# A change to a kernel

A Trainium2 kernel in raw Bass. Each change is traced through the code before it is run; then its result is given, and at the end why.

## The inputs

From the reference program:

~~~python
kernel_name = 'mk_decoder_preln_d1_seqx_r4_3c2e36'
~~~

The reference program's inputs, by name, type and shape:

~~~text
x: float32 [8, 256, 512]
ctx_2048: float32 [8, 256, 512]
mask_BxSx4224_bf0: bool [8, 256, 1056]
L0_attn_w_qkv: float32 [512, 1536]
L0_attn_w_out: float32 [512, 512]
L0_xattn_wq: float32 [512, 512]
L0_xattn_wk: float32 [512, 512]
L0_xattn_wv: float32 [512, 512]
L0_xattn_wo: float32 [512, 512]
L0_ffn_wg: float32 [512, 8]
L0_ffn_W: float32 [8, 512, 512]
L0_ffn_b: float32 [8, 512]
~~~

## The kernel

This version passes the check below. Parts that the changes do not touch are left out, as marked.

~~~python
import math
from contextlib import ExitStack
import concourse.bass as bass
from concourse import mybir
F32 = mybir.dt.float32
F32R = mybir.dt.float32r
BF16 = mybir.dt.bfloat16
F16 = mybir.dt.float16
I32 = mybir.dt.int32
U32 = mybir.dt.uint32
ALU = mybir.AluOpType
ACT = mybir.ActivationFunctionType
AX = mybir.AxisListType
P = 128
B, S, D = 8, 256, 512
DC = D // P
TB = S // P
NT = B * TB
H, HD = 16, 32
HG = P // HD
G = H // HG
E = 8
STAGED = 3
# ... lines 24 to 28 left out
    return bass.AP(tensor=ap.tensor, offset=ap.offset + offset, ap=[list(ap.ap[0])] + dims)
def wait(engine, semaphore, value):
    if not isinstance(value, int) or value > 0:
        engine.wait_ge(semaphore, value)
# ... lines 33 to 35 left out
def three_pass(pe_matmul, out, lhs, rhs, first=True, last=True, before_low=None):
# ... lines 37 to 49 left out
def self_attention(nc, ident, x, w_qkv, w_out, x1, xin, xr, xn, x1_out, x1_last_out, stage, stage_in, next_weights,
                   ctx, ctx_t, experts):
    scale = float(HD) ** -0.5
    LN_UNIT = 15.0 * math.log(2.0)
    NPROB, NPT = HG, 2 * HG
    with ExitStack() as cx:
        sb = lambda n, s, d=F32: cx.enter_context(nc.sbuf_tensor(n, s, d))
        ps = lambda n, s: cx.enter_context(nc.psum_tensor(n, s, F32))
        sem = lambda n: cx.enter_context(nc.semaphore(n))
# ... lines 59 to 84 left out
        consts, tick, tick_sp, tick_pool = sem("a_consts"), sem("a_tick"), sem("a_tick_sp"), sem("a_tick_pool")
# ... lines 86 to 89 left out
        job_done, job_hi, job_ev = sem("a_job_done"), sem("a_job_hi"), sem("a_job_ev")
# ... lines 91 to 99 left out
        SLOTS = {0: ["q2"], 1: ["k2"], 2: ["q3"], 3: ["k3"], 4: ["u0"], 5: ["u1"], 6: ["w0"], 7: ["w1"], 8: ["X0", "X1"],
                 10: ["y0"], 11: ["y1"], 12: ["q0"], 13: ["k0"], 14: ["q1"], 15: ["k1"]}
        NEXT, LATE = ("X0", "X1", "q0", "k0", "q1", "k1"), ("y0", "y1")
        ORDER = [j for s in sorted(SLOTS) for j in SLOTS[s]]
        PROLOGUE = [j for j in ORDER if j in NEXT]
        JOBS, HI_JOBS = len(ORDER), len(ORDER) - len(LATE)
        BANK = {j: i % 3 if i < JOBS - 1 else 1 for i, j in enumerate(ORDER)}
        HI_LAG, LO_LAG, DMA_LAG, RINV_LAG, WIDE_LAG, AV_LAG, R_LAG, ON_LAG, OT_HI_LAG, OT_LAG = 1, 2, 2, 2, 3, 7, 7, 8, 9, 10
        LO_JOB_LAG, PARTS_LAG = 1, {"u": 2, "w": 4}
        PASSES = ((0, 0), (1, 0), (0, 1), (1, 1), (2, 0))
# ... lines 110 to 152 left out
        def number(j, n):
            return [i for i in ORDER if has(i, n)].index(j)
# ... lines 155 to 160 left out
        def hi_at(j, n):
            if isinstance(n, int) and n < 0:
                return PROLOGUE.index(j)
            order = [i for i in ORDER if has(i, n) and i not in LATE]
# ... lines 165 to 167 left out
        def last_in_bank(j, n):
            first = isinstance(n, int) and n < 0
            here = PROLOGUE if first else [i for i in ORDER if has(i, n)]
            before = [i for i in here[:here.index(j)] if BANK[i] == BANK[j]]
# ... lines 172 to 179 left out
        def jobs_before(slot, lag, n):
            before = slot - lag
# ... lines 182 to 279 left out
        def _(pool):
# ... lines 281 to 291 left out
            def v_lower_parts(j, n):
                i, half, before = int(j[1]), v_half(j), v_at(j, n)
# ... lines 294 to 313 left out
            def slot(n, h):
# ... lines 315 to 327 left out
                if g is not None:
                    before = groups_before(h, WIDE_LAG, n)
# ... lines 330 to 363 left out
        CONSTS = 5
        @block.scalar
        def _(act):
# ... lines 367 to 377 left out
            def evac(j, n):
                last = n if j in NEXT else n - 1
# ... lines 380 to 393 left out
            def slot(n, h):
                e = head_at(h, 0, n)
                if e is not None:
                    g, j = divmod(e, HG)
                    act.wait_ge(shift_done, n * H + h + 1)
                    for q, cols in ((0, slice(0, P)), (1, slice(P, 3 * P))):
                        a = nc.scalar.activation(prob[:, e % NPROB, cols], prob[:, e % NPROB, cols], ACT.Exp, scale=-1.0,
                                                 bias=shift[:, e, q:q + 1], accum_out=rsum[:, g, q, j:j + 1])
# ... lines 402 to 424 left out
                if g is not None:
                    before = groups_before(h, R_LAG, n)
# ... lines 427 to 438 left out
        def _(pe):
            def job(j, n):
# ... lines 441 to 453 left out
                if last_in_bank(j, n):
                    pe.wait_ge(job_ev, job_at(*last_in_bank(j, n)) + 1)
# ... lines 456 to 458 left out
                elif crossed(j, n):
                    kind, i = crossed(j, n)[0], int(crossed(j, n)[1])
                    toks = slice(i * P, (i + 1) * P)
                    wait_next_split(pe, 3 * DC if kind == "v" else "qk".index(kind) * DC + i + 1)
# ... lines 463 to 487 left out
            def scores(g, n):
                pe.wait_ge(job_ev, job_at(f"k{g}", n - 1 if f"k{g}" in NEXT else n) + 1)
                wait(pe, mx_done, n * H + g * HG)
                pe.sem_inc(tick_pe, 1)
                products = ((0, 0), (0, 1), (1, 0))
# ... lines 493 to 501 left out
            def values(g, h, n):
                before, of = groups_before(h, AV_LAG, n), n if h >= AV_LAG else n - 1
                first_use = {0: "u1", G // 2: "w1"}.get(g)
                if first_use:
                    pe.wait_ge(v_mid_done, v_at(first_use, of) + 1)
                wait(pe, on_done, before)
                for j in range(HG):
                    pe.wait_ge(pt_in[j], before * 16 + 16)
                pe.sem_inc(tick_pe, 1)
                last = PASSES[-1]
                for a, z in PASSES:
                    if first_use and a == 2:
                        pe.wait_ge(v_done, v_at(first_use, of) + 1)
                    for k, seen, blocks in ((0, slice(0, S), slice(0, 2)), (1, slice(P, S), slice(2, 3))):
                        for j in range(HG):
                            at = (g * HG + j) * HD
                            m = nc.tensor.matmul(o_ps[j * HD:(j + 1) * HD, 0, seen], v_part[a][:, k, at:at + HD],
                                                 pt[:, (g * HG + j) % NPT, 3 * z + blocks.start:3 * z + blocks.stop, :]
                                                 .rearrange("p b s -> p (b s)"),
                                                 start=(a, z, k) == (0, 0, 0), stop=(a, z, k) == (*last, 1))
                m.then_inc(av_done, 1)
                pe.wait_ge(wide_done, before + 1)
                for q in range(TB):
                    m = nc.tensor.matmul(o_ps[:, 1, q * P:(q + 1) * P],
                                         rinv_wide[g % 2][:, q, :, :].rearrange("p j d -> p (j d)"), ident[:],
                                         start=True, stop=True)
                m.then_inc(r_done, 1)
            pe.wait_ge(consts, CONSTS)
# ... lines 530 to 550 left out
        def _(dve):
            def norm_stats(k, t):
                if t == 0:
# ... lines 554 to 557 left out
                    dve.sem_inc(tick, 1)
                nc.vector.bn_stats(stats[:, t, :], xin[:, t, :]).then_inc(ln_dve, 1)
            def norm_sums(k):
                for t in range(TB):
                    dve.wait_ge(ln_dve, k * 5 + 1 + t)
                    dve.sem_inc(tick, 1)
                    nc.vector.bn_aggr(mv[:, t, :], stats[:, t, :]).then_inc(ln_dve, 1)
                dve.wait_ge(ln_dve, k * 5 + 4)
                nc.vector.tensor_scalar(veps[:], mv[:, :, 1], EPS, None, ALU.add).then_inc(ln_dve, 1)
            def norm_apply(k, t):
                dve.wait_ge(ln_rstd, k + 1)
                nc.vector.tensor_scalar(xn[:, t, :], xin[:, t, :], mv[:, t, 0:1], rstd[:, t:t + 1],
                                        ALU.subtract, ALU.mult).then_inc(xn_ready, 1)
            def split_lo(piece):
                dve.wait_ge(w_split_hi, PIECES.index(piece) + 1)
                hi, lo, src = w_piece(piece)
                nc.vector.tensor_tensor(lo, src, hi.bitcast(F32), ALU.subtract).then_inc(w_split, 1)
            def evac(j, n):
                if j in LATE:
# ... lines 577 to 579 left out
                    nc.vector.tensor_tensor(rows, bank(j)[:, :], rows, ALU.add).then_inc(job_ev, 1)
                    return
                dve.wait_ge(job_hi, hi_at(j, n) + 1)
                if j[0] in "uw" and not crossed(j, n):
                    wait(dve, v_done, v_at(j, n) - 3)
                hi, lo, src = parts_of(j, n)
                hi = hi.bitcast(F32) if hi.dtype == F32R else hi
                nc.vector.tensor_tensor(lo, src, hi, ALU.subtract).then_inc(job_ev, 1)
# ... lines 588 to 592 left out
            dve.wait_ge(consts, CONSTS)
# ... lines 594 to 597 left out
            def slot(n, h):
                s = head_at(h, 0, n)
                if s is not None:
                    dve.wait_ge(s_done, n * H + (s // HG + 1) * HG)
                    wait(dve, p_done, n * H + h - NPROB + 1)
                    dve.sem_inc(tick, 1)
                    for q, cols in ((0, slice(0, P)), (1, slice(P, 3 * P))):
                        m = nc.vector.tensor_tensor_reduce(
                            out=prob[:, s % NPROB, cols], in0=s_ps[s % HG][:, q, 0:P * (q + 1)],
                            in1=mask[:, P * (1 - q):], scale=-scale, scalar=BIG, op0=ALU.add, op1=ALU.min,
                            accum_out=nmax[:, s, q:q + 1])
# ... lines 609 to 620 left out
                if g is not None:
                    dve.wait_ge(rs_done, groups_before(h, ON_LAG, n) + 1)
                    nc.vector.tensor_tensor(o_sb[g % 2][:], o_ps[:, 0, :], o_sb[g % 2][:], ALU.mult).then_inc(on_done, 1)
                g = group_at(h, RINV_LAG, n)
                if g is not None:
                    before = groups_before(h, RINV_LAG, n)
                    dve.wait_ge(ex_done, before * HG + HG)
# ... lines 628 to 650 left out
class Routing:
# ... lines 652 to 654 left out
    def __init__(self, nc, cx):
        sb = lambda n, s, d=F32: cx.enter_context(nc.sbuf_tensor("r_" + n, s, d))
        sem = lambda n: cx.enter_context(nc.semaphore("r_" + n))
        self.table = nc.dram_tensor("slots", [self.ROWS, 2], I32).ap()
        self.logits = sb("logits", [P, TB, E])
# ... lines 660 to 663 left out
        self.before, self.ones = sb("before", [P, P], BF16), sb("ones", [P, P], BF16)
# ... lines 665 to 669 left out
        self.consts, self.token_done, self.entries_in = sem("consts"), sem("token_done"), sem("entries_in")
# ... lines 671 to 673 left out
    CONSTS = 8
    def constants(self, nc, pool):
        nc.gpsimd.memset(self.before[:], 1.0).then_inc(self.consts, 1)
        nc.gpsimd.memset(self.ones[:], 1.0).then_inc(self.consts, 1)
        nc.gpsimd.iota(self.rank_i[:], pattern=[[-1, E]], base=E, channel_multiplier=0).then_inc(self.consts, 1)
        nc.gpsimd.iota(self.next_i[:], pattern=[[self.SLOTS_OF, E]], base=0, channel_multiplier=0).then_inc(self.consts, 1)
        nc.gpsimd.iota(self.entry[:, :, 0], pattern=[[P, TB]], base=0, channel_multiplier=1).then_inc(self.token_done, 1)
        pool.wait_ge(self.consts, 4)
        pool.wait_ge(self.token_done, 1)
        nc.gpsimd.tensor_copy(self.rank[:], self.rank_i[:]).then_inc(self.consts, 1)
        nc.gpsimd.tensor_copy(self.next[:], self.next_i[:]).then_inc(self.consts, 1)
        nc.gpsimd.tensor_copy(self.token[:], self.entry[:, :, 0]).then_inc(self.consts, 1)
        nc.gpsimd.affine_select(out=self.before[:], in_=self.before[:], compare_op=ALU.is_gt, fill=0.0, base=0,
                                pattern=[[1, P]], channel_multiplier=-1).then_inc(self.consts, 1)
    def choose(self, nc, dve, n):
        done = n * self.STEPS
        over_e = lambda t: free_ap(t, 0, [[1, TB], [0, E]])
        nc.vector.tensor_reduce(self.lmax[:], self.logits[:], AX.X, ALU.max).then_inc(self.step, 1)
        dve.wait_ge(self.step, done + 1)
        nc.vector.tensor_tensor(self.diff[:], self.logits[:], over_e(self.lmax[:]), ALU.subtract).then_inc(self.diff_done, 1)
        nc.vector.tensor_tensor(self.eq[:], self.logits[:], over_e(self.lmax[:]), ALU.is_equal).then_inc(self.step, 1)
# ... lines 695 to 701 left out
    def gates(self, nc, dve, n):
        dve.wait_ge(self.ex_done, n + 1)
        nc.vector.tensor_reduce(self.gsum[:], self.ex[:], AX.X, ALU.add).then_inc(self.gsum_done, 1)
# ... lines 705 to 720 left out
    def place_tokens(self, nc, dve, n):
        done = n * self.STEPS
        dve.wait_ge(self.ranks_done, n + 1)
        nc.vector.tensor_tensor(self.place[:], self.ranks_ps[:, 0:TB, :], free_ap(self.next[:], 0, [[0, TB], [1, E]]),
                                ALU.add).then_inc(self.step, 1)
        dve.wait_ge(self.step, done + 5)
        nc.vector.tensor_tensor(self.place[:], self.place[:], self.onehot[:], ALU.mult).then_inc(self.step, 1)
        nc.vector.tensor_tensor(self.next[:], self.next[:], self.ranks_ps[:, TB, :], ALU.add).then_inc(self.step, 1)
        dve.wait_ge(self.step, done + 7)
        nc.vector.tensor_reduce(self.slot[:], self.place[:], AX.X, ALU.add).then_inc(self.step, 1)
# ... lines 731 to 733 left out
    def store_entries(self, nc, pool, tick, n):
        pool.wait_ge(self.gate_done, n + 1)
        pool.wait_ge(self.slot_done, n + 1)
        pool.sem_inc(tick, 1)
# ... lines 738 to 740 left out
    def next_tokens(self, nc, pool, tick, n):
        pool.wait_ge(self.entries_in, (n + 1) * 16 * TB)
        pool.sem_inc(tick, 1)
        nc.gpsimd.tensor_scalar(self.token[:], self.token[:], float(S), None, ALU.add).then_inc(self.consts, 1)
        pool.wait_ge(self.consts, n + self.CONSTS + 1)
        pool.sem_inc(tick, 1)
        nc.gpsimd.tensor_copy(self.entry[:, :, 0], self.token[:]).then_inc(self.token_done, 1)
class Blocks:
    COUNT = NT + E - 1
    AHEAD, LOOK = 4, 3
    RX = 6
    KNOWN = -(-((B - 1) * S - E * (P - 1)) // P)
    REST = COUNT + LOOK - KNOWN
    CONSTS = 9
    def __init__(self, nc, cx, x2n, stage):
        sb = lambda n, s, d=F32: cx.enter_context(nc.sbuf_tensor("k_" + n, s, d))
        sem = lambda n: cx.enter_context(nc.semaphore("k_" + n))
        self.x2n, self.stage = x2n, stage
        columns = self.COUNT + self.LOOK
# ... lines 760 to 762 left out
        self.first_i, self.first = sb("first_i", [P, E], I32), sb("first", [P, E])
        self.number, self.over = sb("number", [P, E]), sb("over", [P, E, NT])
        self.blocks, self.cum, self.end = sb("blocks", [P, E]), sb("cum", [P, E, E]), sb("end", [P, E])
# ... lines 766 to 771 left out
        self.consts, self.step = sem("consts"), sem("step")
# ... lines 773 to 776 left out
    def constants(self, nc, pool):
        columns = self.COUNT + self.LOOK
        nc.gpsimd.memset(self.upto[:], 1.0).then_inc(self.consts, 1)
        nc.gpsimd.memset(self.reach[:], 0.0).then_inc(self.consts, 1)
        nc.gpsimd.iota(self.full_i[:], pattern=[[P, NT]], base=0, channel_multiplier=0).then_inc(self.consts, 1)
        nc.gpsimd.iota(self.block_i[:], pattern=[[1, columns]], base=0, channel_multiplier=0).then_inc(self.consts, 1)
        nc.gpsimd.iota(self.first_i[:], pattern=[[Routing.SLOTS_OF, E]], base=0, channel_multiplier=0)\
            .then_inc(self.consts, 1)
        pool.wait_ge(self.consts, 5)
        nc.gpsimd.affine_select(out=self.upto[:], in_=self.upto[:], compare_op=ALU.is_ge, fill=0.0, base=0,
                                pattern=[[1, E], [-1, E]], channel_multiplier=0).then_inc(self.consts, 1)
        nc.gpsimd.tensor_copy(self.full[:], self.full_i[:]).then_inc(self.consts, 1)
        nc.gpsimd.tensor_copy(self.block_no[:], self.block_i[:]).then_inc(self.consts, 1)
        nc.gpsimd.tensor_copy(self.first[:], self.first_i[:]).then_inc(self.consts, 1)
# ... lines 791 to 818 left out
    def known_blocks(self, nc, dve, routing):
        then = lambda instruction: self.then(dve, instruction)
        dve.wait_ge(self.consts, self.CONSTS)
# ... lines 822 to 845 left out
    def entries(self, sp, table, i, k):
# ... lines 847 to 852 left out
        sp.dma_start(place, table[bass.ds(row, P), :]).then_inc(self.tab_in[k % self.RX], 16)
    def rows(self, k, columns):
        place, part = divmod(k % self.RX, self.RX // STAGED)
# ... lines 856 to 858 left out
    def gather(self, pool, tick, k, batches):
        pool.sem_inc(tick, 1)
# ... lines 861 to 863 left out
    def first_gather(self, nc, pool, tick, experts, k):
# ... lines 865 to 869 left out
        self.gather(pool, tick, k, B - 1)
class ExpertWeights:
    BUFFER = (0, 1, 0, 1, 2, 3, 4, 2)
    def __init__(self, nc, cx, stage, xin, xn):
        sb = lambda n: cx.enter_context(nc.sbuf_tensor(n, [P, DC, E * D], F32R))
        sem = lambda n: cx.enter_context(nc.semaphore("e_" + n))
        self.hi, self.lo = sb("w_hi"), sb("w_lo")
        self.stage, self.rows = [[t[:]] for t in stage], [xin[:], xn[:]]
        self.hi_done, self.split = sem("hi_done"), sem("split")
        self.loaded = [sem(f"in{i}") for i in range(max(self.BUFFER) + 1)]
    def add_stages(self, bias_sb):
        self.stage += [[bias_sb[:, 0:DC * D].rearrange("p (c n) -> p c n", c=DC)], self.rows]
# ... lines 882 to 885 left out
    def parts(self, e):
        parts = self.stage[self.BUFFER[e]]
        size = DC // len(parts)
        return [(part, slice(i * size, (i + 1) * size)) for i, part in enumerate(parts)]
    def load(self, sp, w, e):
        if self.earlier(e):
            self.wait_split(sp, self.earlier(e)[-1])
        for part, chunks in self.parts(e):
            sp.dma_start(part, w[e][chunks.start * P:chunks.stop * P, :].rearrange("(c p) n -> p c n", p=P))\
                .then_inc(self.loaded[self.BUFFER[e]], 16)
    def high(self, nc, act, e):
        loads = sum(len(self.parts(i)) for i in self.earlier(e) + [e])
        act.wait_ge(self.loaded[self.BUFFER[e]], 16 * loads)
        for part, chunks in self.parts(e):
            m = nc.scalar.copy(self.place(e)[0][:, chunks, :], part)
        m.then_inc(self.hi_done, 1)
    def low(self, engine, e, pieces=range(DC)):
# ... lines 903 to 906 left out
        for c in pieces:
            part, chunks = next(p for p in self.parts(e) if c in range(p[1].start, p[1].stop))
            engine.tensor_tensor(lo[:, c, :], part[:, c - chunks.start, :], hi[:, c, :].bitcast(F32), ALU.subtract)\
                .then_inc(self.split, 1)
    def wait_split(self, engine, e):
# ... lines 912 to 918 stand in the diff
    KEYS = 2 * S
    KC = KEYS // P
    with ExitStack() as cx:
        sb = lambda n, s, d=F32: cx.enter_context(nc.sbuf_tensor("b_" + n, s, d))
        sem = lambda n: cx.enter_context(nc.semaphore("b_" + n))
        wo_raw = bias_sb[:, 0:DC * D].rearrange("p (c n) -> p c n", c=DC)
        views = cross_views(experts)
        wt_hi, wt_lo = ({n: views[n][part] for n in CROSS_PLACES} for part in range(2))
# ... lines 927 to 932 stand in the diff
        assert TB * D + DC * S == DC * D
        stats, mv = sb("stats", [P, 2, TB, 6]), sb("mv", [P, 2, TB, 2])
        veps, rstd = sb("veps", [P, 2, TB]), sb("rstd", [P, 2, TB])
        expo = sb("expo", [P, TB])
        smax, nmax, rsum, rinv = sb("smax", [P, TB]), sb("nmax", [P, TB]), sb("rsum", [P, TB]), sb("rinv", [P, TB])
        prob = sb("prob", [P, TB, KEYS])
        flat = prob[:].rearrange("p q k -> p (q k)")
        assert KC == DC and KEYS == D and 2 * S == D
        xt3 = flat.rearrange("p (c n) -> p c n", c=DC)
        unused = flat[:, 0:Routing.ROWS // P * 2].bitcast(I32).rearrange("p (k c) -> p k c", c=2)
        assert Routing.ROWS % P == 0
        ring = [cx.enter_context(nc.psum_tensor(f"b_bank{i}", [P, D], F32)) for i in range(RING)]
        wo_in = sem("wo_in")
        wg_in, x_in, xr_in, c_in, ct_in = (sem(n) for n in ("wg_in", "x_in", "xr_in", "c_in", "ct_in"))
        x2_out, xn3_out = x2n_out
        consts, unused_done, init_in = sem("consts"), sem("unused_done"), sem("init_in")
        tick, tick_pool = sem("tick"), sem("tick_pool")
        ln_dve, ln_rstd, xn_ready = sem("ln_dve"), sem("ln_rstd"), sem("xn_ready")
        ln3_dve, ln3_rstd, xn3_ready = sem("ln3_dve"), sem("ln3_rstd"), sem("xn3_ready")
        job_done, job_hi, job_ev = sem("job_done"), sem("job_hi"), sem("job_ev")
        c_hi, c_split = sem("c_hi"), sem("c_split")
# ... lines 954 to 961 stand in the diff
        def order(n):
            return ORDER if not isinstance(n, int) or n < B - 1 else LAST
        def count(j, n, kind):
            return n * len(kind(ORDER)) + kind(order(n)).index(j)
        done_at = lambda j, n: count(j, n, list) + 1
        ev_at = lambda j, n: count(j, n, ev_jobs) + 1
        hi_at = lambda j, n: count(j, n, hi_jobs) + 1
        def has_routing(n):
# ... lines 970 to 977 stand in the diff
            chunked = b[:, :].rearrange("p (c n) -> p c n", c=DC)
            if order(n) is LAST and j[0] == "p":
                return pt_hi[:, :, toks], pt_lo[:, :, toks], chunked
            if order(n) is LAST and j[0] == "o":
                return last_ot_hi[:, i, :], last_ot_lo[:, i, :], b[:, 0:S]
# ... lines 983 to 989 left out
        last_ot_hi, last_ot_lo = ((t[:].rearrange("p k n -> p (k n)")).rearrange("p (c n) -> p c n", c=DC)
                                  for t in (products.xt_hi, products.xt_lo))
        products.take(ring, (xr[:, 0, :], xr[:, 1, :], prob[:, 0, :]))
        block = cx.enter_context(nc.Block())
        @block.sync
        def _(sp):
            chunks = lambda t: t.rearrange("(c p) n -> p c n", p=P)
            channels = lambda b: ctx_t[b * D:(b + 1) * D, :] if isinstance(b, int) else ctx_t[bass.ds(b * D, D), :]
            half = E * D // 2
            def load_bias(i):
                sp.dma_start(bias_sb[:, i * half:(i + 1) * half],
                             bass.AP(tensor=bias.tensor, offset=bias.offset + i * half, ap=[[0, P], [1, half]]))\
                    .then_inc(bias_in, 16)
# ... lines 1003 to 1006 left out
            sp.dma_start(wo_raw, chunks(wo)).then_inc(wo_in, 16)
            sp.dma_start(cin, batch_rows(ctx, 1)).then_inc(c_in, 16)
            sp.wait_ge(x1_out, 16 * (B - 1))
            sp.dma_start(xin[:], batch_rows(x1, 2)).then_inc(x_in, 16)
            sp.wait_ge(x1_last_out, 16)
            sp.dma_start(xr[:], batch_rows(x1, 0)).then_inc(xr_in, 16)
            sp.dma_start(wg_sb[:], chunks(wg)).then_inc(wg_in, 16)
# ... lines 1014 to 1021 stand in the diff
                        sp.wait_ge(xn_ready, n * TB)
                        sp.dma_start(xin[:], batch_rows(x1, n + 2)).then_inc(x_in, 16)
                    sp.wait_ge(ct_split, n + 1)
                    load_ctx_t(n + 2)
                    sp.wait_ge(c_split, n + 1)
                    sp.dma_start(cin, batch_rows(ctx, n + 2)).then_inc(c_in, 16)
                sp.wait_ge(job_ev, ev_at("y1", n))
                sp.dma_start(batch_rows(x2n[:, 0:D], n), x2_sb[:]).then_inc(x2_out, 16)
                if more:
                    sp.dma_start(xr[:], batch_rows(x1, n + 1)).then_inc(xr_in, 16)
                sp.wait_ge(xn3_ready, (n + 1) * TB)
                sp.dma_start(batch_rows(x2n[:, D:], n), xn3_sb[:]).then_inc(xn3_out, 16)
            batch(0, True, True)
            with sp.Fori(1, B - 2) as n:
                batch(n, True, True)
            sp.wait_ge(ct_split, B - 1)
            sp.wait_ge(c_split, B - 1)
            for e in (4, 2):
                experts.load(sp, w, e)
# ... lines 1041 to 1048 stand in the diff
                blocks.entries(sp, routing.table, 0, k)
            experts.wait_split(sp, 5)
            load_bias(0)
            batch(B - 1, False, False)
            products.sync(sp)
        @block.gpsimd
        def _(pool):
            nc.gpsimd.memset(expo[:], -0.5).then_inc(consts, 1)
            pool.wait_ge(consts, 1)
# ... lines 1058 to 1060 left out
            def rstd_ln3(k):
                pool.wait_ge(ln3_dve, k * 5 + 5)
                nc.gpsimd.tensor_tensor(rstd[:, 1, :], veps[:, 1, :], expo[:], ALU.pow).then_inc(ln3_rstd, 1)
            nc.gpsimd.memset(unused, 0).then_inc(unused_done, 1)
            pool.wait_ge(unused_done, 1)
            nc.gpsimd.iota(unused[:, :, 0], pattern=[[1, Routing.ROWS // P]], base=B * S,
                           channel_multiplier=Routing.ROWS // P).then_inc(unused_done, 1)
# ... lines 1068 to 1072 left out
            blocks.constants(nc, pool)
# ... lines 1074 to 1087 left out
            routing.store_entries(nc, pool, tick_pool, B - 2)
            routing.next_tokens(nc, pool, tick_pool, B - 2)
            for stored in x2n_out:
                pool.wait_ge(stored, 16 * (B - 1))
            def rstd_tile(t):
# ... lines 1093 to 1102 stand in the diff
        def _(act):
            def hi_part(j, n):
                act.wait_ge(job_done, done_at(j, n))
                hi, _, src = parts_of(j, n)
                nc.scalar.copy(hi, src).then_inc(job_hi, 1)
# ... lines 1108 to 1113 left out
            def batch(n):
                for j in order(n):
                    if j[0] == "s":
                        q = int(j[1])
                        act.wait_ge(mx_done, n * TB + q + 1)
                        nc.scalar.activation(prob[:, q, :], bank(j, n)[:, :], ACT.Exp, scale=scale,
                                             bias=nmax[:, q:q + 1], accum_out=rsum[:, q:q + 1]).then_inc(ex_done, 1)
                    if j == "s1" and order(n) is ORDER:
                        ctx_t_hi(n + 1)
                    if j in hi_jobs(order(n)):
                        hi_part(j, n)
                    for e in FREE.get((j, n), ()) if isinstance(n, int) else ():
                        experts.high(nc, act, e)
                    if j == route_after(n) and order(n) is ORDER and has_routing(n):
                        routing.exponentials(nc, act, n - 1)
                    if j == "o3" and order(n) is ORDER:
# ... lines 1130 to 1135 left out
            routing.exponentials(nc, act, B - 2)
            batch(B - 1)
            act.wait_ge(job_done, done_at("y1", B - 1))
            experts.high(nc, act, 7)
            products.act(act)
# ... lines 1141 to 1155 stand in the diff
                    pe.wait_ge(job_ev, ev_at(last, of))
            def job(j, n):
                wait_bank(j, n)
                b, i = bank(j, n), int(j[-1])
                toks = slice(i * P, (i + 1) * P)
                rows = slice(i * P, (i + 1) * P)
                chunks = range(DC)
                if j[0] in "XY":
                    if j == "X0":
                        wait(pe, xn_ready, n * TB)
                    if j[0] == "Y":
                        pe.wait_ge(xn3_ready, n * TB + i + 1)
                    src = {"X": xn, "Y": xn3_sb}[j[0]]
                    for c in chunks:
                        m = nc.tensor.transpose(b[:, c * P:(c + 1) * P], src[:, i, c * P:(c + 1) * P], ident[:])
                elif j[0] in "qk":
                    if j == "q0":
                        pe.wait_ge(job_ev, ev_at("X1", n))
# ... lines 1174 to 1176 left out
                elif j[0] == "v":
# ... lines 1178 to 1180 left out
                elif j[0] == "s":
                    if i == 0 and not (isinstance(n, int) and n == 0):
                        pe.wait_ge(job_ev, ev_at("k3", n - 1))
# ... lines 1184 to 1187 left out
                elif j[0] == "p":
                    pe.wait_ge(ex_done, n * TB + i + 1 if order(n) is LAST else (n + 1) * TB)
                    for c in chunks if order(n) is LAST else ():
                        m = nc.tensor.transpose(b[:, c * P:(c + 1) * P], prob[:, i, c * P:(c + 1) * P], ident[:])
                    for k in range(2) if order(n) is ORDER else ():
                        for q in range(TB):
                            m = nc.tensor.transpose(b[:, (k * TB + q) * P:(k * TB + q + 1) * P],
                                                    prob[:, q, (2 * i + k) * P:(2 * i + k + 1) * P], ident[:])
                elif j[0] == "o":
                    if i == 0:
                        pe.wait_ge(job_ev, ev_at("p1", n))
                        wait(pe, c_split, n)
# ... lines 1200 to 1203 left out
                elif j[0] == "y":
                    if i == 0:
                        pe.wait_ge(job_ev, ev_at("o3", n))
                    if i == 0 and isinstance(n, int) and n == 0:
                        pe.wait_ge(wo_split, 2)
                    hi, lo = (last_ot_hi, last_ot_lo) if order(n) is LAST else (ot_hi, ot_lo)
                    m = three_pass(nc.tensor.matmul, b[:, :],
# ... lines 1211 to 1223 stand in the diff
            def batch(n):
                for j in order(n):
                    job(j, n)
# ... lines 1227 to 1232 stand in the diff
            products.pe(pe)
        @block.vector
        def _(dve):
            def norm_stats(which, k, src, done):
                for t in range(TB):
                    nc.vector.bn_stats(stats[:, which, t, :], src[:, t, :]).then_inc(done, 1)
                for t in range(TB):
                    dve.wait_ge(done, k * 5 + 1 + t)
                    dve.sem_inc(tick, 1)
                    nc.vector.bn_aggr(mv[:, which, t, :], stats[:, which, t, :]).then_inc(done, 1)
                dve.wait_ge(done, k * 5 + 4)
                nc.vector.tensor_scalar(veps[:, which, :], mv[:, which, :, 1], EPS, None, ALU.add).then_inc(done, 1)
            def norm_apply(which, dst, src, ready):
                for t in range(TB):
                    nc.vector.tensor_scalar(dst[:, t, :], src[:, t, :], mv[:, which, t, 0:1], rstd[:, which, t:t + 1],
                                            ALU.subtract, ALU.mult).then_inc(ready, 1)
            def ln2_stats(k):
                dve.wait_ge(x_in, (k - 1) * 16)
                dve.sem_inc(tick, 1)
                norm_stats(0, k - 2, xin, ln_dve)
            def ln2_apply(k):
                dve.wait_ge(ln_rstd, k - 1)
                norm_apply(0, xn, xin, xn_ready)
            def lo_part(j, n):
                dve.wait_ge(job_hi, hi_at(j, n))
                hi, lo, src = parts_of(j, n)
                nc.vector.tensor_tensor(lo, src, hi.bitcast(F32), ALU.subtract).then_inc(job_ev, 1)
# ... lines 1260 to 1267 left out
            def scores_max(j, n):
                q = int(j[1])
                dve.wait_ge(job_done, done_at(j, n))
                dve.sem_inc(tick, 1)
                nc.vector.tensor_reduce(smax[:, q:q + 1], bank(j, n)[:, :], AX.X, ALU.max).then_inc(max_done, 1)
                dve.wait_ge(max_done, n * TB + q + 1)
                nc.vector.tensor_scalar(nmax[:, q:q + 1], smax[:, q:q + 1], -scale, None, ALU.mult).then_inc(mx_done, 1)
            def add_output(j, n):
                i = int(j[1])
                if i == 0:
                    dve.wait_ge(xr_in, 16 * (n + 1))
                    wait(dve, x2_out, 16 * n)
                    dve.wait_ge(rinv_done, n + 1)
                dve.wait_ge(job_done, done_at(j, n))
                nc.vector.scalar_tensor_tensor(x2_sb[:, i, :], bank(j, n)[:, :], rinv[:, i:i + 1], xr[:, i, :],
                                               ALU.mult, ALU.add).then_inc(job_ev, 1)
            def move_rows(j, n):
                dve.wait_ge(job_done, done_at(j, n))
                nc.vector.tensor_copy(xt3[:, :, int(j[1]) * P:(int(j[1]) + 1) * P],
                                      bank(j, n)[:, :].rearrange("p (c n) -> p c n", c=DC)).then_inc(job_ev, 1)
# ... lines 1288 to 1302 stand in the diff
                        ctx_t_lo(n + 1)
                    if j == "o3":
                        ctx_lo(n + 1)
                    if j == "p1":
                        nc.vector.reciprocal(rinv[:], rsum[:]).then_inc(rinv_done, 1)
                    if j == "y1":
# ... lines 1309 to 1318 stand in the diff
                first = n * 5 + 3 * t
                dve.wait_ge(job_ev, ev_at(f"y{t}", n))
                dve.sem_inc(tick, 1)
                nc.vector.bn_stats(stats[:, 1, t, :], x2_sb[:, t, :]).then_inc(ln3_dve, 1)
                dve.wait_ge(ln3_dve, first + 1)
                dve.sem_inc(tick, 1)
                nc.vector.bn_aggr(mv[:, 1, t, :], stats[:, 1, t, :]).then_inc(ln3_dve, 1)
                dve.wait_ge(ln3_dve, first + 2)
                nc.vector.tensor_scalar(veps[:, 1, t:t + 1], mv[:, 1, t, 1:2], EPS, None, ALU.add).then_inc(ln3_dve, 1)
            def tile_apply(t, n):
                if t == 0:
                    wait(dve, xn3_out, 16 * n)
                dve.wait_ge(ln3_rstd, n + 1 + t)
# ... lines 1332 to 1338 stand in the diff
                scores_max("s1", n)
                lo_part("p0", n)
                lo_part("p1", n)
                routing.place_tokens(nc, dve, n - 1)
                routing.gates(nc, dve, n - 1)
                nc.vector.reciprocal(rinv[:], rsum[:]).then_inc(rinv_done, 1)
                lo_part("o0", n)
                experts.low(nc.vector, 3, (0, 1))
                lo_part("o1", n)
                experts.low(nc.vector, 3, (2, 3))
                lo_part("o2", n)
                experts.low(nc.vector, 4, (0, 1))
                lo_part("o3", n)
                blocks.known_blocks(nc, dve, routing)
                add_output("y0", n)
                tile_stats(0, n)
                experts.low(nc.vector, 4, (2, 3))
                add_output("y1", n)
# ... lines 1357 to 1360 left out
                move_rows("Y0", n)
                experts.low(nc.vector, 5, (1,))
                move_logits("l0", n)
                move_rows("Y1", n)
                experts.low(nc.vector, 5, (2, 3))
                move_logits("l1", n)
                dve.wait_ge(job_ev, ev_at("l1", n))
                dve.sem_inc(tick, 1)
# ... lines 1369 to 1373 left out
            dve.wait_ge(routing.consts, Routing.CONSTS)
# ... lines 1375 to 1378 left out
            products.dve(dve)
class Products:
    N = B * S
    BLOCKS, AHEAD, LOOK, RX, KNOWN = Blocks.COUNT, Blocks.AHEAD, Blocks.LOOK, Blocks.RX, Blocks.KNOWN
# ... lines 1383 to 1389 left out
    def __init__(self, nc, cx, ident, routing, blocks, experts, x2n_out, bias_sb, bias_in, out):
        sb = lambda n, s, d=F32: cx.enter_context(nc.sbuf_tensor("c_" + n, s, d))
        sem = lambda n: cx.enter_context(nc.semaphore("c_" + n))
        self.nc, self.ident, self.routing, self.blocks, self.experts = nc, ident, routing, blocks, experts
        self.x2n_out, self.bias_sb, self.bias_in, self.out = x2n_out, bias_sb, bias_in, out
# ... lines 1395 to 1411 left out
    def sync(self, sp):
        routing, blocks = self.routing, self.blocks
        BLOCKS, LOOK, RX, KNOWN = self.BLOCKS, self.LOOK, self.RX, self.KNOWN
        sp.wait_ge(routing.entries_in, 16 * NT)
        sp.wait_ge(blocks.at_done, 1)
# ... lines 1417 to 1422 left out
    def pool(self, pool):
        nc, routing, blocks, experts = self.nc, self.routing, self.blocks, self.experts
        BLOCKS, AHEAD, RX, KNOWN, BEHIND, YB, N = self.BLOCKS, self.AHEAD, self.RX, self.KNOWN, self.BEHIND, self.YB, self.N
# ... lines 1426 to 1442 left out
        def scatter(i, k):
# ... lines 1444 to 1446 left out
            pool.sem_inc(tick_pool, 1)
# ... lines 1448 to 1460 left out
    def act(self, act):
        nc, routing, blocks = self.nc, self.routing, self.blocks
        BLOCKS, AHEAD, LOOK, RX = self.BLOCKS, self.AHEAD, self.LOOK, self.RX
# ... lines 1464 to 1468 left out
        def gather_numbers(i, k):
            act.wait_ge(tab_in[k % RX], (turn(i, k) + 1) * 16)
            act.sem_inc(tick_act, 1)
# ... lines 1472 to 1484 left out
    def pe(self, pe):
        nc, ident, routing, blocks, experts = self.nc, self.ident, self.routing, self.blocks, self.experts
        BLOCKS, RX, KNOWN = self.BLOCKS, self.RX, self.KNOWN
# ... lines 1488 to 1500 left out
        def product(i, k):
            m = number_of(i, k)
            if k == KNOWN:
                pe.wait_ge(blocks.owner_done, 1)
# ... lines 1505 to 1507 left out
            pe.wait_ge(experts.split, e * DC + DC)
            if k >= 2:
                pe.wait_ge(bias_done, m - 1)
            y = three_pass(nc.tensor.matmul, y_ps[k % 2][:, :],
                           ([xt_hi[:, k % 2, c * P:(c + 1) * P] for c in range(DC)],
                            [xt_lo[:, k % 2, c * P:(c + 1) * P] for c in range(DC)]),
                           ([wt_hi[:, c, bass.ds(e * D, D)] for c in range(DC)],
                            [wt_lo[:, c, bass.ds(e * D, D)] for c in range(DC)]))
# ... lines 1516 to 1524 left out
    def dve(self, dve):
        nc, routing, blocks, experts = self.nc, self.routing, self.blocks, self.experts
        BLOCKS, RX, KNOWN, YB = self.BLOCKS, self.RX, self.KNOWN, self.YB
        number_of, turn, rows, owner_i = blocks.number_of, blocks.turn, blocks.rows, blocks.owner_i
        column, tab, bias_sb, bias_in, out_done = self.column, blocks.tab, self.bias_sb, self.bias_in, self.out_done
# ... lines 1530 to 1533 left out
        def finish(i, k):
            m = number_of(i, k)
            if k == KNOWN:
                dve.wait_ge(blocks.owner_done, 1)
            e = dve.value_load(owner_i[0:1, bass.ds(m, 1)] if not isinstance(m, int) else owner_i[0:1, m:m + 1],
# ... lines 1539 to 1544 left out
            nc.vector.tensor_tensor(y_sb[k % YB], y_ps[k % 2][:, :], bias_sb[:, bass.ds(e * D, D)], ALU.add)\
# ... lines 1546 to 1548 left out
            nc.vector.scalar_tensor_tensor(y_sb[k % YB], y_sb[k % YB], gate, rows(k, slice(0, D)),
                                           ALU.mult, ALU.add).then_inc(fin_done, 1)
        def step(i, k):
# ... lines 1552 to 1555 left out
            if isinstance(i, int) and k in LOWS:
                experts.low(nc.vector, *LOWS[k])
            if isinstance(i, int) and k == 1:
                blocks.other_blocks(nc, dve, routing)
            if k >= 1:
# ... lines 1561 to 1567 stand in the diff
        x2n = nc.dram_tensor("x2n", [B * S, 2 * D], F32).ap()
        stage_tensor = lambda i: cx.enter_context(nc.sbuf_tensor(f"stage{i}", [P, DC, D], F32))
        stage = [stage_tensor(i) for i in range(STAGED)]
        sem = lambda n: cx.enter_context(nc.semaphore(n))
        x1_out, x1_last_out, x2n_out = sem("x1_out"), sem("x1_last_out"), (sem("x2_out"), sem("xn3_out"))
        rows_tensor = lambda n: cx.enter_context(nc.sbuf_tensor(n, [P, TB, D], F32))
        xin, xr, xn = rows_tensor("xin"), rows_tensor("xr"), rows_tensor("xn")
        stage_in = [sem(f"stage_in{i}") for i in range(STAGED)]
        experts = ExpertWeights(nc, cx, stage, xin, xn)
        self_attention(nc, ident, x, w_qkv, w_out, x1, xin, xr, xn, x1_out, x1_last_out, stage, stage_in, (wq, wk, wv),
                       ctx, ctx_t, experts)
        routing = Routing(nc, cx)
        blocks = Blocks(nc, cx, x2n, stage)
        bias_sb, bias_in = cx.enter_context(nc.sbuf_tensor("bias_sb", [P, E * D], F32)), sem("bias_in")
# ... lines 1582 to 1588 stand in the diff
    import concourse.bacc as bacc
    import numpy as np
    from concourse.bass_utils import run_bass_kernel_spmd
    rows = lambda t: np.ascontiguousarray(np.asarray(t).reshape(B * S, D))
# ... lines 1593 to 1599 stand in the diff
    args = [nc.dram_tensor(n, a.shape, mybir.dt.from_np(a.dtype), kind="ExternalInput").ap()
            for n, a in arrays.items()]
    out = nc.dram_tensor("result", [B * S, D], F32, kind="ExternalOutput").ap()
    program(nc, *args, out)
    r = run_bass_kernel_spmd(nc, [arrays], core_ids=[0])
    return r.results[0]["result"].reshape(B, S, D)
~~~

## The check

Each version is built for the chip and then run in the instruction-level simulator with its race detector on. The run must end, and the outputs must be finite and agree with the reference within bounds. A version can fail by a data race, a semaphore race, a deadlock, NaN or inf, wrong values, a read of memory that it has not written, or a refusal by the build. The simulator fills memory that was never written with NaN and refuses most reads of bytes that still belong to an earlier tile. The race detector takes semaphore waits and drains, with what follows from them, as order. Queue order serves between TensorE's matmuls and transposes, except in the row-tile case below; on another engine it does not order a compute instruction's write after an earlier compute instruction's read, whatever the distance. It also counts as data races, when nothing orders them, two engines on one PSUM bank and 32-partition quadrant, reads included; two matmuls from different row tiles of one tiling mode into one bank and quadrant; and two Pool instructions in which different Q7 cores both read or both write the same 16 partitions, the cores being counted from each operand's start partition. A wait on an engine's compute instruction covers its earlier compute instructions. Most reads of SBUF or PSUM bytes last written under another tensor's name are refused, padding included.

## Change 1, to the kernel above

~~~diff
--- before.py
+++ after.py
@@ -912,7 +912,7 @@
         engine.wait_ge(self.split, e * DC + DC)
     def last_in(self, b):
         return max(e for e in range(E) if self.BUFFER[e] == b)
-def cross_attention(nc, ident, routing, blocks, products, x1, x1_out, x1_last_out, ctx, ctx_t, wo, wg,
+def cross_attention(nc, ident, routing, blocks, products, x1, x1_out, x1_last_out, ctx, ctx_t, wo, wg, wg_t,
                     x2n, x2n_out, xin, xr, xn, x2_sb, xn3_sb, bias, bias_sb, bias_in, stage, w, experts):
     scale = float(D) ** -0.5
     RING = 7
@@ -927,6 +927,9 @@
         (kt_hi, kt_lo), (xt_hi, xt_lo), (qt_hi, qt_lo) = views["kt"], views["xt"], views["qt"]
         (v_hi, v_lo), (pt_hi, pt_lo), (ot_hi, ot_lo) = views["values"], views["pt"], views["ot"]
         wg_sb = sb("wg", [P, DC, E])
+        wg_all = bias_sb[:].rearrange("p (e n) -> p e n", e=E)
+        unwanted = sb("unwanted", [P, 2, D], BF16)
+        wg_all_in, dots_done = sem("wg_all_in"), sem("dots_done")
         flat = stage[CONTEXTS][:].rearrange("p c n -> p (c n)")
         cin = flat[:, 0:TB * D].rearrange("p (t n) -> p t n", t=TB)
         cin_t = flat[:, TB * D:].rearrange("p (c n) -> p c n", c=DC)
@@ -954,8 +957,18 @@
         ct_hi, ct_split = sem("ct_hi"), sem("ct_split")
         wo_split = sem("wo_split")
         max_done, mx_done, ex_done, rinv_done = sem("max_done"), sem("mx_done"), sem("ex_done"), sem("rinv_done")
-        ORDER = ("X0 X1 s0 s1 q0 q1 p0 p1 q2 q3 o0 o1 o2 o3 k0 y0 y1 k1 k2 k3 v0 Y0 Y1 v1 l0 l1").split()
+        ORDER = ("X0 X1 s0 s1 q0 q1 p0 p1 q2 q3 o0 o1 o2 o3 k0 y0 y1 k1 k2 k3 v0 v1").split()
         FRONT = "Xqkv"
+        DOTS = {"k1": 1, "k2": 1, "k3": 1, "v0": 2, "v1": 1, "+X1": 2, "+s0": 2, "+s1": 1, "+q0": 1, "+q1": 1, "+p1": 1,
+                "+q2": 1, "+q3": 1}
+        LAST_DOTS = {"k1": 2, "k2": 2, "k3": 2, "v0": 5, "v1": 5}
+        assert sum(DOTS.values()) == sum(LAST_DOTS.values()) == TB * E
+        def dots_behind(j, n):
+            whole = LAST_DOTS if isinstance(n, int) and n == B - 2 else DOTS
+            def part(dots, key):
+                first = sum(c for i, c in enumerate(dots.values()) if i < list(dots).index(key)) if key in dots else 0
+                return range(first, first + dots.get(key, 0))
+            return part(whole, j), part(DOTS, "+" + j) if has_routing(n) else ()
         LAST = "s0 s1 p0 p1 o0 o1 o2 o3 y0 y1 Y0 l0 Y1 l1".split()
         ev_jobs = lambda js: [j for j in js if j[0] != "s"]
         hi_jobs = lambda js: [j for j in js if j[0] not in "syYl"]
@@ -970,8 +983,11 @@
             return not isinstance(n, int) or n > 0
         def route_after(n):
             return "q3"
+        def number(j, n):
+            i = order(n).index(j)
+            return i % RING if order(n) is LAST or i < 2 * RING else RING - 4 + (i - 2 * RING) % 4
         def bank(j, n):
-            return ring[order(n).index(j) % RING]
+            return ring[number(j, n)]
         def parts_of(j, n):
             b, i = bank(j, n), int(j[-1])
             toks = slice(i * P, (i + 1) * P)
@@ -1014,8 +1030,8 @@
             for e in (0, 1):
                 experts.load(sp, w, e)
             sp.wait_ge(wo_split, 2)
-            experts.load(sp, w, 5)
-            load_bias(1)
+            sp.dma_start(bias_sb[:], bass.AP(tensor=wg_t.tensor, offset=wg_t.offset, ap=[[0, P], [1, E * D]]))\
+                .then_inc(wg_all_in, 16)
             def batch(n, more, load):
                 if load:
                     if not (isinstance(n, int) and n == 0):
@@ -1041,8 +1057,11 @@
             sp.wait_ge(job_ev, ev_at("X1", B - 2))
             experts.load(sp, w, 6)
             batch(B - 2, True, False)
-            for e in (3, 7):
-                experts.load(sp, w, e)
+            experts.load(sp, w, 3)
+            sp.wait_ge(dots_done, (B - 1) * TB * E)
+            experts.load(sp, w, 5)
+            load_bias(1)
+            experts.load(sp, w, 7)
             sp.wait_ge(blocks.known_done, 2)
             sp.wait_ge(routing.entries_in, 16 * TB * (B - 1))
             for k in range(Blocks.KNOWN):
@@ -1093,10 +1112,10 @@
                 pool.wait_ge(ln3_dve, (B - 1) * 5 + 3 * (t + 1))
                 nc.gpsimd.tensor_tensor(rstd[:, 1, t:t + 1], veps[:, 1, t:t + 1], expo[:, t:t + 1], ALU.pow)\
                     .then_inc(ln3_rstd, 1)
+            rstd_tile(0)
             blocks.first_gather(nc, pool, tick_pool, experts, 0)
-            rstd_tile(0)
+            rstd_tile(1)
             blocks.first_gather(nc, pool, tick_pool, experts, 1)
-            rstd_tile(1)
             products.pool(pool)
         FREE = {("q3", B - 2): (0,), ("k3", B - 2): (1,), ("v1", B - 2): (2,), ("p1", B - 1): (3, 4), ("o3", B - 1): (5, 6)}
         @block.scalar
@@ -1141,15 +1160,14 @@
         @block.tensor
         def _(pe):
             def wait_bank(j, n):
-                before = order(n).index(j) - RING
-                if before >= 0:
-                    last, of = order(n)[before], n
+                same = [i for i in order(n)[:order(n).index(j)] if number(i, n) == number(j, n)]
+                if same:
+                    last, of = same[-1], n
                 elif isinstance(n, int) and n < 1:
                     return
                 else:
                     of = n - 1
-                    there = len(order(of))
-                    last = order(of)[max(i for i in range(there) if i % RING == before + RING)]
+                    last = [i for i in order(of) if number(i, of) == number(j, n)][-1]
                 if last[0] == "s":
                     pe.wait_ge(ex_done, of * TB + int(last[1]) + 1)
                 else:
@@ -1211,13 +1229,9 @@
                                    ([hi[:, c, toks] for c in chunks], [lo[:, c, toks] for c in chunks]),
                                    ([wt_hi["o"][:, c, :] for c in chunks], [wt_lo["o"][:, c, :] for c in chunks]))
                 else:
-                    if order(n) is LAST:
-                        pe.wait_ge(job_ev, ev_at(f"Y{i}", n))
-                    elif i == 0:
-                        pe.wait_ge(job_ev, ev_at("Y1", n))
-                    if i == 0 and isinstance(n, int) and n == 0:
+                    pe.wait_ge(job_ev, ev_at(f"Y{i}", n))
+                    if i == 0:
                         pe.wait_ge(wg_in, 16)
-                        pe.wait_ge(routing.consts, Routing.CONSTS)
                     for c in chunks:
                         m = nc.tensor.matmul(b[:, 0:E], xt3[:, c, toks], wg_sb[:, c, :], start=c == 0, stop=c == DC - 1)
                 m.then_inc(job_done, 1)
@@ -1227,6 +1241,7 @@
                     if j == ("o3" if order(n) is ORDER else "s1") and has_routing(n):
                         routing.count(nc, pe, n - 1)
             batch(0)
+            pe.wait_ge(routing.consts, Routing.CONSTS)
             with pe.Fori(1, B - 1) as n:
                 batch(n)
             batch(B - 1)
@@ -1288,15 +1303,37 @@
             def move_logits(j, n):
                 dve.wait_ge(job_done, done_at(j, n))
                 nc.vector.tensor_copy(routing.logits[:, int(j[1]), :], bank(j, n)[:, 0:E]).then_inc(job_ev, 1)
+            def dot(i, n):
+                e, t = divmod(i, TB)
+                if i == 0 and isinstance(n, int) and n == 0:
+                    dve.wait_ge(wg_all_in, 16)
+                if i == 0:
+                    dve.wait_ge(xn3_ready, (n + 1) * TB)
+                    dve.sem_inc(tick, 1)
+                if i >= 2 or has_routing(n):
+                    dve.wait_ge(dots_done, n * TB * E + i - 1)
+                    dve.sem_inc(tick, 1)
+                nc.vector.tensor_tensor_reduce(out=unwanted[:, i % 2, :], in0=xn3_sb[:, t, :], in1=wg_all[:, e, :], scale=1.0,
+                                               scalar=0.0, op0=ALU.mult, op1=ALU.add,
+                                               accum_out=routing.logits[:, t, e:e + 1]).then_inc(dots_done, 1)
             def batch(n):
                 of = {"s": scores_max, "y": add_output, "Y": move_rows, "l": move_logits}
                 for j in order(n):
                     of.get(j[0], lo_part)(j, n)
                     if j == route_after(n) and has_routing(n):
-                        dve.wait_ge(job_ev, ev_at("l1", n - 1))
+                        dve.wait_ge(dots_done, n * TB * E)
                         dve.sem_inc(tick, 1)
                         routing.choose(nc, dve, n - 1)
                         routing.gates(nc, dve, n - 1)
+                    if j == "k1":
+                        wait(dve, xn3_out, 16 * n)
+                        dve.wait_ge(ln3_rstd, n + 1)
+                        norm_apply(1, xn3_sb, x2_sb, xn3_ready)
+                    own, before = dots_behind(j, n)
+                    for i in own:
+                        dot(i, n)
+                    for i in before:
+                        dot(i, n - 1)
                     if j == "k0" and has_routing(n):
                         routing.place_tokens(nc, dve, n - 1)
                     if j == "s1":
@@ -1309,10 +1346,6 @@
                         dve.wait_ge(job_ev, ev_at("y1", n))
                         dve.sem_inc(tick, 1)
                         norm_stats(1, n, x2_sb, ln3_dve)
-                    if j == "k1":
-                        wait(dve, xn3_out, 16 * n)
-                        dve.wait_ge(ln3_rstd, n + 1)
-                        norm_apply(1, xn3_sb, x2_sb, xn3_ready)
                     if j in ("p1", "o1") and (not isinstance(n, int) or n < B - 2):
                         (ln2_stats if j == "p1" else ln2_apply)(n + 2)
             def tile_stats(t, n):
@@ -1332,7 +1365,7 @@
                 nc.vector.tensor_scalar(xn3_sb[:, t, :], x2_sb[:, t, :], mv[:, 1, t, 0:1], rstd[:, 1, t:t + 1],
                                         ALU.subtract, ALU.mult).then_inc(xn3_ready, 1)
             def last_batch(n):
-                dve.wait_ge(job_ev, ev_at("l1", n - 1))
+                dve.wait_ge(dots_done, n * TB * E)
                 dve.sem_inc(tick, 1)
                 routing.choose(nc, dve, n - 1)
                 scores_max("s0", n)
@@ -1561,7 +1594,7 @@
                 finish(i, k - 1)
         self.blocks_loop(dve, step)
         finish(0, BLOCKS - 1)
-def program(nc, x, ctx, ctx_t, w_qkv, w_out, wq, wk, wv, wo, wg, w, bias, out):
+def program(nc, x, ctx, ctx_t, w_qkv, w_out, wq, wk, wv, wo, wg, wg_t, w, bias, out):
     with ExitStack() as cx:
         ident = cx.enter_context(nc.sbuf_tensor("ident", [P, P], F32))
         x1 = nc.dram_tensor("x1", [B * S, D], F32).ap()
@@ -1582,7 +1615,7 @@
         experts.add_stages(bias_sb)
         x2_sb, xn3_sb = rows_tensor("x2_sb"), rows_tensor("xn3_sb")
         products = Products(nc, cx, ident, routing, blocks, experts, x2n_out, bias_sb, bias_in, out)
-        cross_attention(nc, ident, routing, blocks, products, x1, x1_out, x1_last_out, ctx, ctx_t, wo, wg,
+        cross_attention(nc, ident, routing, blocks, products, x1, x1_out, x1_last_out, ctx, ctx_t, wo, wg, wg_t,
                         x2n, x2n_out, xin, xr, xn, x2_sb, xn3_sb, bias, bias_sb, bias_in, stage, w, experts)
 def kernel(x, ctx_2048, mask_BxSx4224_bf0, L0_attn_w_qkv, L0_attn_w_out, L0_xattn_wq, L0_xattn_wk, L0_xattn_wv,
            L0_xattn_wo, L0_ffn_wg, L0_ffn_W, L0_ffn_b):
@@ -1593,7 +1626,8 @@
     columns = lambda t: np.swapaxes(np.asarray(t), -1, -2)
     arrays = {"x": rows(x), "ctx": rows(ctx_2048), "ctx_t": columns(ctx_2048).reshape(B * D, S), "w_qkv": L0_attn_w_qkv,
               "w_out": L0_attn_w_out, "wq": columns(L0_xattn_wq), "wk": columns(L0_xattn_wk),
-              "wv": columns(L0_xattn_wv), "wo": columns(L0_xattn_wo), "wg": L0_ffn_wg, "w": columns(L0_ffn_W),
+              "wv": columns(L0_xattn_wv), "wo": columns(L0_xattn_wo), "wg": L0_ffn_wg, "wg_t": columns(L0_ffn_wg),
+              "w": columns(L0_ffn_W),
               "bias": L0_ffn_b}
     arrays = {f"in_{n}": np.ascontiguousarray(a) for n, a in arrays.items()}
     nc = bacc.Bacc("TRN2", target_bir_lowering=False, num_devices=1)
~~~

### Trace

1. Hunks in order.
   - `cross_attention` gains `wg_t`.
   - New names: `wg_all` (a view of `bias_sb`), `unwanted` [P,2,D] BF16 (2048 bytes per partition), and semaphores `wg_all_in` and `dots_done`.
   - `ORDER` loses Y0, Y1, l0 and l1. `DOTS`, `LAST_DOTS` and `dots_behind` are added.
   - `number` remaps PSUM ring banks from position 14 on.
   - The sync queue loads `wg_t` into all of `bias_sb`. Expert 5 and `load_bias(1)` move behind `dots_done`.
   - The Pool order of `rstd_tile` and `first_gather` changes.
   - PE: `wait_bank` uses `number`, the l jobs wait on their own Y, and the routing constants wait moves between `batch(0)` and the loop.
   - DVE: `dot` is added, the routing wait becomes `dots_done`, and `norm_apply` at k1 moves earlier in the loop body. `last_batch` waits on `dots_done`.
   - `program` and `kernel` pass `wg_t`.

2. Banks. `ORDER` now has 22 jobs. Positions 0 to 13 take banks 0..6 twice. From k0 at 14 the banks are 3 (k0), 4 (y0), 5 (y1), 6 (k1), 3 (k2), 4 (k3), 5 (v0), 6 (v1).
   - For k2, `same` holds s1 (3), s.14 = k0 and position 10 (o0), which is also bank 3; `same[-1]` is k0, so the wait is on `ev_at("k0", n)`.
   - For X0 of the next batch, bank 0 was last used at position 7 (p1), and `[...][-1]` finds it.
   - For s1 of the next batch, bank 3, the last user is k2.
   - The LAST order uses `i % RING`, and its first users look up batch n-1 by bank number. Each bank user is awaited, so no bank conflict appears.

3. Weights for the dots. Who writes `wg_all` before it is read? `sp.dma_start(bias_sb[:], ... ap=[[0, P], [1, E * D]])` fills 4096 floats per partition, after `sp.wait_ge(wo_split, 2)` has released `wo_raw` in the same tensor. `wg_t` is [E, D] after `columns`, so row e starts at e*512, matching `rearrange("p (e n) -> p e n", e=E)`. The first dot of batch 0 waits `wg_all_in` 16. The name is `bias_sb` on both sides. This one is sound.

4. Counts of dots. `DOTS` in dict order: k1 0; k2 1; k3 2; v0 3,4; v1 5; +X1 6,7; +s0 8,9; +s1 10; +q0 11; +q1 12; +p1 13; +q2 14; +q3 15. The sum is 16 = TB*E. `LAST_DOTS` gives 2+2+2+5+5 = 16. Both satisfy the assert. `dots_behind` returns own dots plus, if `has_routing(n)`, the "+" dots of batch n-1.

5. Batch 0 on DVE. At k1, `norm_apply(1, ...)` writes `xn3_sb` after `ln3_rstd` 1; the statistics were issued at y1, which precedes k1 in `ORDER`. Dot 0 waits `xn3_ready` 2. Dots 2 and up wait `dots_done` >= i-1: dot 2 waits 1, so dot 0 has finished with `unwanted[:, 0]`; dot 5 waits 4. Batch 0 issues dots 0..5, so `dots_done` reaches 6. `has_routing(0)` is false, so no "+" dots are issued and the routing wait is skipped.

6. Batch 1 on DVE, n = 1. Behind X1: dots 6,7 of batch 0 (total 8). Behind s0: 8,9 (10). Behind s1: 10 (11). Behind q0: 11 (12). Behind q1: 12 (13). Behind p1: 13 (14). Behind q2: 14 (15). Their waits are `0*16 + i - 1`, from 5 to 13, all reachable.

7. Now j == "q3". Question: is dot 15 issued before the wait that needs it? The body order is `of.get(j[0], lo_part)(j, n)`, then `if j == route_after(n) and has_routing(n): dve.wait_ge(dots_done, n * TB * E)`, then the k1 block, then `own, before = dots_behind(j, n)` and the dots. `route_after` returns "q3". The wait therefore asks for 1*2*8 = 16, while only 15 dots have been issued. Dot 15 stands after this wait in the same DVE stream.

8. Can anything else raise `dots_done` to 16? The only printed increment is `.then_inc(dots_done, 1)` in `dot`, called only from this loop on DVE. The semaphore is created in this function and is otherwise only awaited (by `sp` before expert 5 and in `last_batch`). The own dots of batch 1 start at k1, further behind the same wait. DVE halts for ever at q3 of batch 1.

9. Would the other engines get past it? PE needs `job_ev` of later DVE jobs, such as o0, so it stalls. ACT's `job_done` waits stall with it. `sp` waits for `ev_at("y1", 1)`. All stop; nothing releases DVE.

10. Middle and last trips, for completeness. For a general n the wait is 16n, with 16(n-1)+15 issued: the shortfall is one each time. `last_batch` would be fine, since `LAST_DOTS` issues all 16 in batch B-2; that difference shows the steady batches are the faulty ones. Batch B-2 itself still has the "+q3" dot behind its own wait.

11. Does something fail before that? `tensor_tensor_reduce` takes two SBUF inputs, `xn3_sb` and `bias_sb`, both starting at partition 0. The accumulator target is the fp32 `routing.logits`; the elementwise output is BF16 into SBUF. The Trainium skill states FP32 internal compute. Whether the builder objects to a BF16 `out` with an fp32 accumulator the Trainium skill does not say; the accumulated value itself is not narrow. `unwanted` costs 2 KiB of space while `bias_sb` is reused, and the total cannot be formed from the printed lines.

12. Races before batch 1's q3: writes of `unwanted` alternate by parity under the i-1 wait. `routing.logits` columns are each written once in that span, with no reader yet. `xn3_sb` is stored by `sp` and read by dots, both reads. No earlier race is found. The Pool swap puts `rstd_tile(0)` before the first gather, late in the run, and `sp` loads expert 5 only after 7*16 = 112 dots; neither is reached.

13. Weighing: the shortfall of one at q3 of batch 1 is certain on every schedule and follows from printed lines alone. A build refusal over the BF16 output or over space is only possible and has no supporting line. The forecast is a hang, with DVE waiting for its own later dot.

Verdict before the run: it deadlocks (chance of passing: 3 in 100).

### Result

The version deadlocked.

~~~text
DeadlockException: Deadlock detected!
simulate(): machine quiescent with 17 timeline(s) still parked — deadlock:
  Core 0: DVE waits for an instruction of its own.
  The program has branches, so an instruction said to be still to come may never run.
  Core 0: DVE is stuck at I-7448 (EventSemaphore, just before kernel.py:691): b_dots_done (Sem211) is 15 and must be >= 16. DVE I-8707 (ISA, kernel.py:1316) adds 1 on each pass of its loop, and DVE is stuck in that loop at I-7448; 41 more instructions would add to it.
  Core 0: ACT is stuck at I-5382 (Activation, kernel.py:710): r_diff_done (Sem168) is 0 and 
~~~

## Trying a fix

Step 7 found this fault: `b_dots_done` is 15 and must be at least 16, because `"+q3": 1` leaves dot 15 behind the `route_after` wait. Issuing it behind q2 supplies the missing increment and leaves the routing point, which ACT shares, in place.

~~~diff
--- before.py
+++ after.py
@@ -961,5 +961,5 @@
         FRONT = "Xqkv"
         DOTS = {"k1": 1, "k2": 1, "k3": 1, "v0": 2, "v1": 1, "+X1": 2, "+s0": 2, "+s1": 1, "+q0": 1, "+q1": 1, "+p1": 1,
-                "+q2": 1, "+q3": 1}
+                "+q2": 2}
         LAST_DOTS = {"k1": 2, "k2": 2, "k3": 2, "v0": 5, "v1": 5}
         assert sum(DOTS.values()) == sum(LAST_DOTS.values()) == TB * E
~~~

Dots 14 and 15 now follow q2, so 16n increments precede the wait at q3 in every steady batch and in batch B - 2. The table still sums to 16, and dot 15 waits only for 14 increments of its batch. `LAST_DOTS` is unchanged. The remaining risk is a fault the deadlock hid: a race on `xn3_sb` or `bias_sb`, the bank remapping, or the late expert loads. The printed waits appear to cover these. Chance of passing: 85 in 100.

The patched version passed the check.

The run passed, as forecast: dot 15 behind q2 is ahead of the q3 wait, and none of the feared hidden faults showed. The patched version was not run on a chip. The patch cures the fault and keeps the full count of 16n in the wait; it gives up only the dot's place behind q3. The Pool reordering, the bank remapping and the moved expert loads were tested only together.

## Why change 1 failed

The rule that decides the case is the code's program order: an engine that waits for a count has to have issued all that count ahead of the wait, if it is the only one to raise the semaphore. Before the change, the q3 wait asked for `ev_at("l1", n - 1)`, an event that the previous batch had issued in full. The PSUM page of the Trainium skill calls the VectorE queue strict FIFO, so a chip would hang too (not run).

The trace in hindsight. The trace's forecast of a deadlock was right. Step 7 decided it, from the order of the q3 wait and the dots in the loop body; step 8 closed the escape by finding one increment only.

Step 9 is false in "ACT's `job_done` waits stall with it": the message has ACT at `r_diff_done`, 0, which `choose` would raise behind the stuck wait. Its "`sp` waits for `ev_at("y1", 1)`" is likely false too: `sp.wait_ge(c_split, n + 1)` comes earlier and needs 2, which `ctx_lo(n + 1)` at o3 would supply; the body of `ctx_lo` is left out. PE's stall on `job_ev` "such as o0" is likely not its first stop: `routing.count(nc, pe, n - 1)` follows o3, before k0 asks for o0's event, and would need the result of `choose`; the body of `count` is left out.

Step 11 left open a build refusal over the BF16 output or space; the run reached the simulator, and the patched version passes with both unchanged.

To carry over. When work is spread over the steps of a loop by a table, check that the last share is issued before the same engine's wait for the full count in that step, since a check of the table's sum does not show its order.
